# A change to a kernel

A Trainium2 kernel in raw Bass. Each change is traced through the code before it is run; then its result is given, and at the end why.

## The inputs

From the reference program:

~~~python
kernel_name = 'mk_gnn_preln_d4_gnn_r8_636a00'
~~~

The reference program's inputs, by name, type and shape:

~~~text
x: float32 [6250, 128]
src: int32 [106250]
dst: int32 [106250]
edge_attr3_4x1: float32 [106250, 4, 1]
edge_type_64: int32 [106250]
edge_weight1: float32 [106250, 1]
L0_gnn_W_self0: float32 [128, 128]
L0_gnn_W_neigh0: float32 [128, 128]
L0_gnn_b0: float32 [128]
L0_gnn_W_self1: float32 [128, 128]
L0_gnn_W_neigh1: float32 [128, 128]
L0_gnn_b1: float32 [128]
L0_gnn_W_self2: float32 [128, 128]
L0_gnn_W_neigh2: float32 [128, 128]
L0_gnn_b2: float32 [128]
L1_gnn_coeffs_t: float32 [3]
L1_gnn_lin_weight: float32 [3, 128, 128]
L1_gnn_lin_bias: float32 [3, 128]
L1_gnn_att_src: float32 [3, 1, 4, 32]
L1_gnn_att_dst: float32 [3, 1, 4, 32]
L3_gnn_weight: float32 [16, 128, 128]
L3_gnn_w_comp: float32 [64, 16]
L3_gnn_h_bias: float32 [128]
L3_gnn_loop_weight: float32 [128, 128]
~~~

## The kernel

This version passes the check below. Parts that the changes do not touch are left out, as marked.

~~~python
from contextlib import ExitStack
import concourse.bass as bass
from concourse import mybir
F32 = mybir.dt.float32
BF16 = mybir.dt.bfloat16
I32 = mybir.dt.int32
ALU = mybir.AluOpType
ACT = mybir.ActivationFunctionType
AX = mybir.AxisListType.X
P = 128
NODES = 6250
FEAT = 128
HEADS = 4
HC = FEAT // HEADS
EDGES = 106250
RELS = 64
BASES = 16
COEFS = 3
BLOCKS = -(-NODES // P)
LAST = NODES - (BLOCKS - 1) * P
ROWS = BLOCKS * P
EP = P
EC = -(-EDGES // EP)
CT = 10
CU = 6
CHUNKS = -(-EC // (CT * CU)) * CU
CI = CHUNKS // CU
CB = CT * BLOCKS
EW = CHUNKS * CT
SU = 10
SI = -(-EC // SU)
SPARE = EP * EC - EDGES
LIVE = EC - SPARE
PART_RUNS = [(0, 112), (112, P - 1)]
UNROLL = 16
HALF = UNROLL // 2
MAX_TILES = (EDGES + BLOCKS * P) // P
TILES = -(-MAX_TILES // UNROLL) * UNROLL
ITERS = TILES // UNROLL
RING = 4
W = 8
AUX = FEAT + HEADS
GB = 7
GI = BLOCKS // GB
BIG = float(2.0 ** 100)
TINY = float(2.0 ** -126)
LN_EPS = 1e-5
SLOPE = 0.2
assert 0 <= SPARE < EC and CI * CU * CT == EW and EC <= EW and GB * GI == BLOCKS
assert TILES % 8 == 0 and TILES // 8 <= P and CB <= 512
SUMS = ["sage0 F", "sage1 F", "sage2 F", "gat F",
        "rk0 F", "rk0 R", "rk1 F", "rk1 R", "rk2 F", "rk2 R", "rk3 F", "rk3 R", "rel F"]
SCALED = SUMS[3:]
ROWS_NAMED = ["sage0 F", "rk0 F", "rk0 R", "rel F"]
QUAD = 4
QUADS = TILES // QUAD
QRING = 4
WINDOW = 8
WINDOWS = TILES // WINDOW
SLOTS = 9
SLOT_BANKS = 3
PAD_BLOCKS = 44
assert TILES % PAD_BLOCKS == 0 and PAD_BLOCKS < BLOCKS
SUM_WORDS = (BLOCKS + SLOTS - 1) * AUX
WHOLE = [(0, BLOCKS)]
SEVENTHS = [(n * GB, (n + 1) * GB) for n in range(GI)]
THIRDS = [(0, 17), (17, 33), (33, BLOCKS)]
TABLES = {"sage0": WHOLE, "sage1": SEVENTHS, "sage2": SEVENTHS, "gat": SEVENTHS, "peak": WHOLE,
          "rk0": WHOLE, "rk1": THIRDS, "rk2": THIRDS, "rk3": THIRDS}
PAUSES = {"sage0 F": 5, "sage1 F": 4, "sage2 F": 14, "peak F": SI - 23}
def gnn_kernel(nc, x, src, dst, edge_attr, edge_type, edge_weight, W_self0, W_neigh0, b0, W_self1,
               W_neigh1, b1, W_self2, W_neigh2, b2, coeffs, lin_weight, lin_bias, att_src, att_dst,
               rel_weight, w_comp, h_bias, loop_weight, out):
    with ExitStack() as ctx:
        def sb(name, shape, dt=F32):
            return ctx.enter_context(nc.sbuf_tensor(name, shape, dt))
        def sem(name):
            return ctx.enter_context(nc.semaphore(name))
        def dram(name, shape, dt=F32):
            return nc.dram_tensor(name, shape, dt, kind="Internal").ap()
# ... lines 81 to 89 left out
        X = sb("X", [P, BLOCKS, FEAT])
        H = sb("H", [P, BLOCKS, FEAT])
        work = sb("work", [P, 2 * SUM_WORDS])
        K = work[:, 0:BLOCKS * FEAT].rearrange("p (b f) -> p b f", f=FEAT)
        sums_flat = {"R": work[:, 0:SUM_WORDS], "F": work[:, SUM_WORDS:]}
        SUM_OF = {key: flat.rearrange("p (b f) -> p b f", f=AUX)[:, 0:BLOCKS, :] for key, flat in sums_flat.items()}
        ACC, ACC_R = SUM_OF["F"], SUM_OF["R"]
        lists = {"F": sb("list_F", [P, TILES, W]), "R": sb("list_R", [P, TILES, W])}
        rows_of_list = {"F": sb("rows_F", [P, TILES], I32), "R": sb("rows_R", [P, TILES], I32)}
        slot_of = {"F": sb("slot_F", [1, TILES], I32), "R": sb("slot_R", [1, TILES], I32)}
        rows = sb("rows", [P, UNROLL, AUX])
        onehot = sb("onehot", [P, UNROLL, P])
        iota_i = sb("iota_i", [P, P], I32)
        part_i = sb("part_i", [P, 1], I32)
        iota = sb("iota", [P, P])
# ... lines 105 to 119 left out
        PEAK = sb("PEAK", [P, BLOCKS, HEADS])
        ADM = sb("ADM", [P, BLOCKS, 2 * HEADS])
        REC = sb("REC", [P, BLOCKS, HEADS])
# ... lines 123 to 139 left out
        PARTS = 3
        NV = PARTS * 2 * HEADS
        groups_bf = hflat[:, 0:2 * RING * P].bitcast(BF16)
        onehot4 = groups_bf[:, 0:2 * RING * P].rearrange("p (s t e) -> p s t e", s=2, t=RING)
        member4 = groups_bf[:, 2 * RING * P:].rearrange("p (s t e) -> p s t e", s=2, t=RING)
        at = 2 * RING * P
        ADM_PARTS = hflat[:, at:at + BLOCKS * NV // 2].bitcast(BF16).rearrange("p (b k h) -> p b k h", b=BLOCKS, k=PARTS)
# ... lines 147 to 152 left out
        W_REL = work[:, 0:RELS * FEAT]
        W_MIX = work[:, 2048:2048 + RELS * FEAT]
        K_LAST = work[:, 8704:8704 + BLOCKS * FEAT].rearrange("p (b f) -> p b f", f=FEAT)
        SQ = 4 * 512
        stage = lists["R"][:, :, :].rearrange("p t w -> p (t w)")[:, 0:3 * SQ].rearrange("p (s n) -> p s n", s=3)
        bases_sb = work[0:BASES, 2048 + RELS * FEAT:2048 + RELS * FEAT + 4096].rearrange("b (i o) -> b i o", o=32)
        def place(at, n, dt=F32, p=EP):
            v = work[0:p, at:at + n]
            return v if dt == F32 else v.bitcast(dt)
# ... lines 162 to 171 left out
        earlier, ones, zeros = (work[:, at:at + n // 2].bitcast(BF16) for at, n in ((EW * 15, P), (EW * 15 + 64, P), (EW * 15 + 128, 512)))
# ... lines 173 to 175 left out
        member_bf = work[0:EP, 850:850 + CU * CB // 2].bitcast(BF16).rearrange("p (s n) -> p s n", s=CU)
        rank_t = work[0:EP, 2330:2330 + CB]
        carry = work[:, 2830:2830 + BLOCKS]
        small = work[:, 2880:2880 + 5 * BLOCKS].rearrange("p (k b) -> p k b", k=5)
        small_i = work[:, 3150:3150 + BLOCKS].bitcast(I32)
        tile_no_i = work[:, 11060:11068].bitcast(I32)
        tile_no = work[:, 11068:11076]
        tile_blk = work[:, 11076:11084]
        tile_blk_i = work[:, 11084:11092].bitcast(I32)
        tile_slot = work[:, 11092:11100]
        tile_bank = work[:, 11500:11516].rearrange("p (k j) -> p k j", k=2)
        tile_slot_i = work[:, 11516:11524].bitcast(I32)
        tile_cmp = work[:, 11100:11100 + 8 * BLOCKS].rearrange("p (t b) -> p t b", b=BLOCKS)
        ps = ctx.enter_context(nc.psum_tensor("ps", [P, 8, 512], F32))
        half_of = [ps[:, SLOT_BANKS * n:SLOT_BANKS * (n + 1), :] for n in range(2)]
        raw_blank = sem("raw_blank")
        spare_ready = sem("spare_ready")
        raw_loaded = sem("raw_loaded")
        weights_loaded = sem("weights_loaded")
        x_loaded = sem("x_loaded")
        iotas = sem("iotas")
        consts = sem("consts")
        pads_ready = sem("pads_ready")
        pads_written = sem("pads_written")
# ... lines 200 to 230 left out
        share_members = sem("share_members")
        rows_turned = sem("rows_turned")
# ... lines 233 to 260 left out
        def quads_before(name):
            return QUADS * SUMS.index(name)
        def windows_before(name):
            return WINDOWS * SUMS.index(name)
        def quad_of_rows(q):
            return rows[:, q % QRING * QUAD:(q % QRING + 1) * QUAD, :].rearrange("p t f -> p (t f)")
        def quad_there(name, q):
            return 16 * (1 if name == "gat F" else QUAD) * (q // QRING + 1)
        def table_at(eng, name):
            eng.wait_ge(table_written, 16 * parts_through(name))
        def parts_through(name):
            names = list(TABLES)
            return sum(len(TABLES[other]) for other in names[:names.index(name) + 1])
        def blocks_of_tiles(engine, t):
            _, values = nc.values_load_multi_w_load_instructions(
                block_of[0:1, t:t + UNROLL], engines=(engine,), min_val=0, max_val=BLOCKS - 1,
                skip_runtime_bounds_check_because="each is a count of BLOCKS - 1 comparisons")
            return values
        def blocks_of_body(engine, i):
            _, values = nc.values_load_multi_w_load_instructions(
                block_of[0:1, bass.ds(i * UNROLL, UNROLL)], engines=(engine,), min_val=0, max_val=BLOCKS - 1,
                skip_runtime_bounds_check_because="each is a count of BLOCKS - 1 comparisons")
            return values
        def firsts_of(engine, key, w, n):
            _, values = nc.values_load_multi_w_load_instructions(
                slot_of[key][0:1, w * WINDOW:(w + n) * WINDOW].rearrange("o (w j) -> o w j", j=WINDOW)[:, :, 0], engines=(engine,),
                min_val=0, max_val=(BLOCKS - 1) * AUX,
                skip_runtime_bounds_check_because="each is AUX times a count of BLOCKS - 1 comparisons")
            return values
        def slots_of(engine, key, w):
            _, values = nc.values_load_multi_w_load_instructions(
                slot_of[key][0:1, w * WINDOW + 1:(w + 1) * WINDOW], engines=(engine,),
                min_val=0, max_val=2 * 512 + AUX,
                skip_runtime_bounds_check_because="each block has a tile, so that eight tiles in a row are of eight blocks in a row at most")
            return values
        block = ctx.enter_context(nc.Block())
        @block.sync
        def _(sp):
# ... lines 299 to 311 left out
            for k, key in enumerate("FR"):
                sp.wait_ge(blocks_ready, k + 1)
                sp.dma_start(slot_dram[key].rearrange("(p j) -> p j", j=8), tile_slot_i[0:TILES // 8, :]).then_inc(blocks_written, 16)
                if key == "F":
                    sp.dma_start(block_dram.rearrange("(p j) -> p j", j=8), tile_blk_i[0:TILES // 8, :]).then_inc(blocks_written, 16)
                sp.wait_ge(blocks_written, 32 if key == "F" else 48)
                sp.dma_start(slot_of[key][:, :], slot_dram[key].rearrange("(o t) -> o t", o=1)).then_inc(blocks_loaded, 16)
            def load_list(k, key):
                for q in range(SU):
                    sp.wait_ge(scattered[q], 16 * len(range(q, EC, SU)) * (k + 1))
                sp.dma_start(lists[key][:, :, :].rearrange("p t w -> p (t w)"),
                             list_dram[key][0:P * TILES, :].rearrange("(p t) w -> p (t w)", p=P)).then_inc(list_loaded, 16)
            n = 0
            for name, parts in TABLES.items():
# ... lines 326 to 337 left out
                if name == "peak":
# ... lines 339 to 342 left out
                    for q in range(QUADS):
                        if q < QRING:
                            sp.wait_ge(spilled[q], 16 * (QUADS // QRING))
                        else:
                            sp.wait_ge(quad_summed, quads_before("gat F") + q - QRING + 1)
                        sp.dma_start(quad_of_rows(q), gat_rows[q]).then_inc(quad_landed["gat F"][q % QRING], 16)
                if name == "sage0":
                    for q in range(4):
# ... lines 351 to 379 left out
        def _(pool):
            nc.gpsimd.iota(iota_i[:, :], pattern=[[1, P]], base=0, channel_multiplier=0).then_inc(iotas, 1)
            nc.gpsimd.iota(part_i[:, :], pattern=[[0, 1]], base=0, channel_multiplier=1).then_inc(iotas, 1)
            nc.gpsimd.iota(tile_no_i, pattern=[[1, 8]], base=0, channel_multiplier=8).then_inc(iotas, 1)
            nc.gpsimd.iota(rows_of_list["F"][:, :], pattern=[[0, TILES // PAD_BLOCKS], [P, PAD_BLOCKS]], base=0, channel_multiplier=1).then_inc(iotas, 1)
            nc.gpsimd.iota(spare_i, pattern=[[1, SPARE]], base=LIVE, channel_multiplier=EC).then_inc(iotas, 1)
            def scatter(key, c):
                pool.indirect_dma_start(out=list_dram[key], out_offset=bass.IndirectOffsetOnAxis(ap=to_row[key][:, c:c + 1], axis=0),
                                        in_=lists[key][0:EP, c, :], in_offset=None).then_inc(scattered[c % SU], 16)
            pool.wait_ge(pads_written, 32)
            for c in range(EC):
                if c % (CU * CT) == 0:
                    pool.wait_ge(records_ready, c // (CU * CT) + 1)
                if c == LIVE:
                    pool.wait_ge(spare_ready, 1)
                scatter("F", c)
            def gathers(name, from_table):
                key, n0 = name[-1], quads_before(name)
                for q in range(QUADS):
                    if n0 + q >= QRING:
                        pool.wait_ge(quad_summed, n0 + q - QRING + 1)
                    for s in range(QUAD):
                        t = q * QUAD + s
                        pool.indirect_dma_start(out=rows[:, t % UNROLL, 0:FEAT], out_offset=None, in_=from_table,
                                                in_offset=bass.IndirectOffsetOnAxis(ap=rows_of_list[key][:, t:t + 1], axis=0)
                                                ).then_inc(quad_landed[name][q % QRING], 16)
            def peak_gathers():
                for q in range(QUADS):
                    if q >= QRING:
                        pool.wait_ge(spilled[q % QRING], 16 * (q // QRING))
                        pool.wait_ge(alphas_moved, q - QRING + 1)
                    for s in range(QUAD):
                        t = q * QUAD + s
                        pool.indirect_dma_start(out=rows[:, t % UNROLL, :], out_offset=None, in_=gat_table,
                                                in_offset=bass.IndirectOffsetOnAxis(ap=rows_of_list["F"][:, t:t + 1], axis=0)
                                                ).then_inc(peak_landed[q % QRING], 16)
# ... lines 416 to 438 left out
        def _(act):
# ... lines 440 to 450 left out
            def store_window(key, w, m0, firsts):
                act.wait_ge(window_summed, m0 + w + 1)
                nc.scalar.copy(sums_flat[key][:, bass.ds(firsts[w % 10], SLOTS * AUX)].rearrange("p (k f) -> p k f", k=SLOT_BANKS),
                               half_of[w % 2][:, :, 0:SLOTS * AUX // SLOT_BANKS]).then_inc(window_stored, 1)
            def store_windows(name):
                key, m0 = name[-1], windows_before(name)
                for w in range(WINDOWS):
                    if w % 10 == 0:
                        firsts = firsts_of(mybir.EngineType.Activation, key, w, 10)
                    store_window(key, w, m0, firsts)
            def root_of(k):
                act.wait_ge(variance, k + 1)
                nc.scalar.sqrt(stat[:, 2, :], stat[:, 1, :]).then_inc(root, 1)
            def peak_pass():
                for q in range(QUADS):
                    act.wait_ge(alphas_moved, q + 1)
                    if q >= 2:
                        act.wait_ge(peak_summed, q - 1)
                    for t in range(q * QUAD, (q + 1) * QUAD):
                        for h in range(HEADS - 1):
                            ins = nc.scalar.mul(diag[:, t % (2 * QUAD), h, :], ident[:, :], share[:, t, h:h + 1])
                        ins.then_inc(diag_ready, 1)
            def share_and_sums():
                m0 = windows_before("gat F")
                for i in range(ITERS + 2):
                    for g in range(UNROLL // RING):
                        if i < ITERS:
                            act.wait_ge(rows_turned, i * (UNROLL // RING) + g + 3)
                            nc.scalar.copy(member4[:, g % 2, :, :].rearrange("p t e -> p (t e)"), ps[:, 7, :]).then_inc(turned_copied, 1)
                        if g == 0 and 1 <= i <= ITERS:
                            act.wait_ge(shares_raw, i)
# ... lines 482 to 487 left out
            def copy_turned(k):
                c = GI * k
                for g in range(GI):
                    act.wait_ge(dense_turned, c + g + 1)
                    if g >= 2:
                        act.wait_ge(dense_out, c + g - 1)
                    for n in range(2 if k < 3 else 1):
                        ins = nc.scalar.copy(turned[g % 2][n][:, :, :].rearrange("p g f -> p (g f)"),
                                             ps[:, 2 * n:2 * n + 2, :].rearrange("p k f -> p (k f)")[:, 0:GB * P])
                    ins.then_inc(dense_copied, 1)
# ... lines 498 to 512 left out
            for g in range(GI):
                act.wait_ge(dense_turned, GI * 4 + g + 1)
                nc.scalar.copy(H[:, g * GB:(g + 1) * GB, :].rearrange("p g f -> p (g f)"),
                               ps[:, g % 4 * 2:g % 4 * 2 + 2, :].rearrange("p k f -> p (k f)")[:, 0:GB * P]).then_inc(dense_copied, 1)
            store_windows("rel F")
        class Steps:
            def __init__(self, dve):
                self.dve, self.n, self.reg, self.per = dve, 0, None, 0
            def __call__(self, ins, wait=True):
                self.n += 1
                ins.then_inc(step, 1)
                if wait:
                    self.dve.wait_ge(step, self.n if self.reg is None else self.reg * self.per + (self.n - self.skipped))
            def enter(self, reg, per, start=0):
                self.reg, self.per, self.n0, self.skipped = reg, per, self.n, per * start
            def leave(self, trips):
                assert self.n - self.n0 == self.per, (self.n - self.n0, self.per)
                self.n = self.n0 + self.per * trips
                self.reg = None
        @block.vector
        def _(dve):
            v = nc.vector
            def move(into, of):
                return v.tensor_scalar(into, of, 1.0, None, ALU.mult)
            st = Steps(dve)
            dve.sem_inc(chunk_ranked, 2)
            dve.sem_inc(fetch_read, 1)
            for view, n, at in ((src_i, 1, ROWS), (dst_i, 1, ROWS), (type_i, 1, 0), (norm_f, 1, 0.0), (attr_f, HEADS, 0.0)):
                v.memset(view[:, LIVE * n:], at).then_inc(raw_blank, 1)
            dve.wait_ge(iotas, 5)
            st(v.tensor_copy(iota[:, :], iota_i[:, :]), False)
            st(v.tensor_copy(iota_bf[:, :], iota_i[:, :]), False)
            st(v.tensor_copy(part[:, :], part_i[:, :]), False)
            st(v.tensor_copy(tile_no, tile_no_i))
            v.tensor_scalar(ident[:, :], iota[:, :], part[:, 0:1], None, ALU.is_equal).then_inc(consts, 1)
            v.tensor_scalar(earlier[:, :], iota[:, :], part[:, 0:1], None, ALU.is_gt).then_inc(consts, 1)
            v.memset(ones[:, :], 1.0).then_inc(consts, 1)
            v.memset(zeros[:, :], 0.0).then_inc(consts, 1)
            v.memset(naught[:, :], 0.0).then_inc(consts, 1)
            st(v.tensor_scalar(valid[:, :], part[:, :], float(LAST), None, ALU.is_lt), False)
            st(v.memset(X[:, BLOCKS - 1, :], 0.0), False)
            for key in "FR":
                st(v.memset(lists[key][:, :, :], 0.0))
                st(v.tensor_copy(lists[key][:, :, 0], rows_of_list["F"][:, :]), False)
                if key == "F":
                    st(v.tensor_scalar(lists[key][:, :, 1], rows_of_list["F"][:, :], float(RELS), None, ALU.mult), False)
# ... lines 559 to 563 left out
            def blocks_of_nodes(key, near):
                st(v.tensor_scalar(key_t, near, 7, None, ALU.arith_shift_right))
                st(v.tensor_copy(hi_f[key], key_t))
            def records():
                st(v.tensor_tensor(self_f, src_i, dst_i, ALU.is_equal))
                for key, near, far in (("F", dst_i, src_i), ("R", src_i, dst_i)):
# ... lines 570 to 576 left out
                    st(v.tensor_tensor(rec[:, :, 0], pos_all, far, ALU.add))
                    st(v.tensor_copy(rec[:, :, 3:3 + HEADS], attr_f.rearrange("p (c h) -> p c h", h=HEADS)))
                rec = lists["F"][0:EP, 0:EW, :]
                st(v.scalar_tensor_tensor(out=rec[:, :, 1], in0=src_i, scalar=float(RELS), in1=type_i, op0=ALU.mult, op1=ALU.add))
                st(v.tensor_copy(rec[:, :, 7], norm_f))
            def members(key, i, t, m0):
                dve.wait_ge(chunk_summed, i * CU + (m0 + t + 1))
                hi = hi_f[key][:, bass.ds(i * CU * CT + t * CT, CT)].unsqueeze(2).to_broadcast([EP, CT, BLOCKS])
                v.tensor_tensor(member_bf[:, t, :].rearrange("p (c b) -> p c b", b=BLOCKS), hi,
                                iota[0:EP, 0:BLOCKS].unsqueeze(1).to_broadcast([EP, CT, BLOCKS]),
                                ALU.is_equal).then_inc(chunk_members, 1)
            blocks_of_nodes("F", dst_i)
            for k, key in enumerate("FR"):
                m0 = 2 * k * CHUNKS
                with dve.Fori(0, CI) as i:
                    for t in range(CU):
                        members(key, i, t, m0)
                if k == 0:
                    dve.wait_ge(pads_written, 32)
                    records()
                dve.wait_ge(counts_closed, k + 1)
                st(v.tensor_reduce(small[:, 0, :], ps[:, 6, 0:CB].rearrange("p (c b) -> p b c", b=BLOCKS), AX, ALU.add))
                st(v.tensor_scalar(small_i, small[:, 0, :], float(P - 1), None, ALU.add))
                st(v.tensor_scalar(small_i, small_i, 7, None, ALU.arith_shift_right))
# ... lines 601 to 623 left out
                v.tensor_copy(tile_slot_i, tile_slot).then_inc(blocks_ready, 1)
                m0 += CHUNKS
                with dve.Fori(0, CI) as i:
                    st.enter(i, 3 * CU + 3)
                    for t in range(CU):
                        members(key, i, t, m0)
                    for t in range(CU):
                        dve.wait_ge(chunk_summed, i * CU + (m0 + t + 1 + CU))
                        rank3 = rank_t.rearrange("p (c b) -> p c b", b=BLOCKS)
                        st(v.tensor_tensor(rank3, ps[0:EP, t % 3, 0:CB].rearrange("p (c b) -> p c b", b=BLOCKS),
                                           carry[0:EP, :].unsqueeze(1).to_broadcast([EP, CT, BLOCKS]), ALU.add))
                        st(v.tensor_tensor(rank_t, rank_t, member_bf[:, t, :], ALU.mult))
                        st(v.tensor_reduce(pos_f[:, t * CT:(t + 1) * CT], rank3, AX, ALU.add), False)
                        v.tensor_tensor(carry, carry, ps[:, 3 + t % 3, 0:BLOCKS], ALU.add).then_inc(chunk_ranked, 1)
                        dve.wait_ge(chunk_ranked, i * CU + (k * CHUNKS + t + 1 + 2))
                    st(v.tensor_copy(key_n, pos_f))
                    st(v.tensor_scalar(key_q, key_n, 7, None, ALU.arith_shift_right))
                    st(v.tensor_scalar(key_n, key_n, P - 1, None, ALU.bitwise_and))
                    v.scalar_tensor_tensor(out=to_row[key][:, bass.ds(i * CU * CT, CU * CT)], in0=key_n, scalar=float(TILES),
                                           in1=key_q, op0=ALU.mult, op1=ALU.add).then_inc(records_ready, 1)
                    st.leave(CI)
# ... lines 645 to 660 left out
            def name_rows(key, word):
                if word == 1:
                    v.tensor_copy(rows_of_list[key][:, :], lists[key][:, :, 1]).then_inc(rows_named, 1)
                else:
                    v.tensor_copy(rows_of_list[key][:, :], lists[key][:, :, 0]).then_inc(rows_named, 1)
            def wide(a):
                return a.unsqueeze(2).to_broadcast([P, BLOCKS, FEAT])
            def heads(a):
                return a.rearrange("p b (h c) -> p (b h) c", c=HC)
            def over_heads(a):
                return a.rearrange("p b h -> p (b h)").unsqueeze(2).to_broadcast([P, BLOCKS * HEADS, HC])
            def norm_relu(k, K=K, parts=()):
# ... lines 673 to 679 left out
                st(v.reciprocal(stat[:, 3, :], stat[:, 2, :]))
                for lo, hi in parts:
                    v.scalar_tensor_tensor(out=H[:, lo:hi, :], in0=H[:, lo:hi, :], scalar=0.0,
                                           in1=stat[:, 3, lo:hi].unsqueeze(2).to_broadcast([P, hi - lo, FEAT]), op0=ALU.max, op1=ALU.mult).then_inc(dense_in, 1)
                if parts:
                    return None
                return v.scalar_tensor_tensor(out=H[:, :, :], in0=H[:, :, :], scalar=0.0, in1=wide(stat[:, 3, :]), op0=ALU.max, op1=ALU.mult)
            def members_of_window(name, w):
                m0, L = windows_before(name), lists[name[-1]]
                if m0 + w >= 2:
                    dve.wait_ge(window_stored, m0 + w - 1)
                for q in (2 * w, 2 * w + 1):
                    slots = slice(q % QRING * QUAD, (q % QRING + 1) * QUAD)
                    v.tensor_tensor(onehot[:, slots, :], iota[:, :].unsqueeze(1).to_broadcast([P, QUAD, P]),
                                    L[:, q * QUAD:(q + 1) * QUAD, 2].unsqueeze(2).to_broadcast([P, QUAD, P]),
                                    ALU.is_equal).then_inc(quad_members, 1)
            def scale_quad(name, q, weights, aux):
                slots, tiles = slice(q % QRING * QUAD, (q % QRING + 1) * QUAD), slice(q * QUAD, (q + 1) * QUAD)
                dve.wait_ge(quad_landed[name][q % QRING], quad_there(name, q))
                if aux is not None:
                    st(move(rows[:, slots, FEAT:AUX], aux[:, tiles, :]), False)
                at = rows[:, slots, 0:FEAT]
                if weights is None:
                    v.tensor_tensor(at, at, lists[name[-1]][:, tiles, 7].unsqueeze(2).to_broadcast([P, QUAD, FEAT]), ALU.mult).then_inc(quad_scaled, 1)
                else:
                    at = at.rearrange("p t (h c) -> p t h c", c=HC)
                    v.tensor_tensor(at, at, weights[:, tiles, :].unsqueeze(3).to_broadcast([P, QUAD, HEADS, HC]), ALU.mult).then_inc(quad_scaled, 1)
            def sums_begin(name):
                v.memset(SUM_OF[name[-1]][:, 0, :], 0.0).then_inc(sums_clear, 1)
                members_of_window(name, 0)
            def sums_end(name):
                dve.wait_ge(window_stored, windows_before(name) + WINDOWS)
            def block_sums(name, weights=None, aux=None):
                sums_begin(name)
                for w in range(WINDOWS):
                    if name in SCALED:
                        scale_quad(name, 2 * w, weights, aux)
                    if w + 1 < WINDOWS:
                        members_of_window(name, w + 1)
                    if name in SCALED:
                        scale_quad(name, 2 * w + 1, weights, aux)
                sums_end(name)
            def dense(k):
                pair, c = k < 3, GI * k
                def mean_of(g):
                    blocks = slice(g * GB, (g + 1) * GB)
                    if g >= 2:
                        dve.wait_ge(dense_turned, c + g - 1)
                    v.tensor_tensor(means[g % 2][:, :, :], ACC[:, blocks, 0:FEAT],
                                    rdeg[:, blocks].unsqueeze(2).to_broadcast([P, GB, FEAT]), ALU.mult).then_inc(dense_in, 1)
                if pair:
                    mean_of(0)
# ... lines 732 to 752 left out
            for g in range(FEAT // 8):
                dve.wait_ge(rel_mixed, g + 1)
                v.tensor_copy(W_MIX.rearrange("p (r o) -> p o r", o=FEAT)[:, g * 8:(g + 1) * 8, :],
                              ps[:, 6 + g % 2, :].rearrange("p (o r) -> p o r", r=RELS)).then_inc(rel_copied, 1)
            dve.wait_ge(list_loaded, 16)
            st(v.tensor_copy(rows_of_list["F"][:, :], lists["F"][:, :, 1]))
            v.tensor_scalar(rows_of_list["F"][:, :], rows_of_list["F"][:, :], 6, None, ALU.arith_shift_right).then_inc(rows_named, 1)
            st(v.memset(rows[:, :, FEAT:], 1.0), False)
            dve.wait_ge(rel_kept, 16)
            for k in range(3):
                block_sums(f"sage{k} F")
                if k == 0:
                    st(v.tensor_scalar(rdeg[:, :], ACC[:, :, FEAT], 1.0, None, ALU.max))
                    st(v.reciprocal(rdeg[:, :], rdeg[:, :]))
                table_at(dve, f"sage{k}")
                dense(k)
            st(v.tensor_tensor(X[:, :, :], X[:, :, :], H[:, :, :], ALU.add))
            st(norm_relu(1))
            dense(3)
            for vec, into in ((a_src, PEAK[:, :, :]), (a_dst, ADM[:, :, 0:HEADS])):
                st(v.tensor_tensor(K, H[:, :, :], vec[:, :].unsqueeze(1).to_broadcast([P, BLOCKS, FEAT]), ALU.mult))
                st(v.tensor_reduce(into, K.rearrange("p b (h c) -> p b h c", c=HC), AX, ALU.add))
            v.memset(peak_tile[:, 0, 1:2], 0.0).then_inc(table_ready, 1)
# ... lines 776 to 779 left out
            def peak_largest(q, j, blk):
                dve.wait_ge(peak_read, q + 1)
                if q or j:
                    dve.wait_ge(peak_added, q * QUAD + j)
                at = ADM[:, bass.ds(blk, 1), HEADS:].rearrange("p b h -> p (b h)")
                v.tensor_tensor(at, at, peak4[:, q % 2, j * HEADS:(j + 1) * HEADS], ALU.max).then_inc(peak_added, 1)
            def peak_operands(q, between):
                slots, tiles = slice(q % 2 * QUAD, (q % 2 + 1) * QUAD), slice(q * QUAD, (q + 1) * QUAD)
                node = lists["F"][:, tiles, 2].unsqueeze(2).to_broadcast([P, QUAD, P])
                numbers = iota[:, :].unsqueeze(1).to_broadcast([P, QUAD, P])
                dve.wait_ge(peak_landed[q % QRING], 16 * QUAD * (q // QRING + 1))
                move(share[:, tiles, :], rows[:, q % QRING * QUAD:(q % QRING + 1) * QUAD, FEAT:AUX]).then_inc(alphas_moved, 1)
                v.tensor_tensor(onehot[:, slots, :], numbers, node, ALU.is_equal).then_inc(peak_members, 1)
                between(0)
                v.tensor_tensor(absent[:, slots, :], numbers, node, ALU.not_equal).then_inc(peak_members, 1)
                between(1)
                dve.wait_ge(alphas_moved, q + 1)
                v.tensor_tensor(diag[:, slots, HEADS - 1, :], ident[:, :].unsqueeze(1).to_broadcast([P, QUAD, P]),
                                share[:, tiles, HEADS - 1].unsqueeze(2).to_broadcast([P, QUAD, P]), ALU.mult).then_inc(peak_members, 1)
                between(2)
            def peaks_of(q):
                dve.wait_ge(peak_summed, q + 1)
                v.tensor_reduce(peak4[:, q % 2, :], ps[:, q % 2 * QUAD:(q % 2 + 1) * QUAD, :].rearrange("p k (h e) -> p (k h) e", h=HEADS),
                                AX, ALU.max).then_inc(peak_read, 1)
# ... lines 804 to 806 left out
                def between(j):
                    if q >= 2:
                        peak_largest(q - 2, j, blk[(q - 2) % QRING * QUAD + j])
# ... lines 810 to 813 left out
            for q in (QUADS - 2, QUADS - 1):
                for j in range(QUAD):
                    peak_largest(q, j, blk[q % QRING * QUAD + j])
                if q == QUADS - 2:
                    peaks_of(QUADS - 1)
            dve.wait_ge(peak_added, TILES)
            table_at(dve, "peak")
            st(v.tensor_tensor(PEAK[:, :, :], ADM[:, :, HEADS:], ADM[:, :, 0:HEADS], ALU.add))
            st(v.scalar_tensor_tensor(out=ADM[:, :, HEADS:], in0=PEAK[:, :, :], scalar=SLOPE, in1=PEAK[:, :, :], op0=ALU.mult, op1=ALU.max))
            st(v.tensor_copy(ident_bf, ident[:, :]), False)
            st(v.tensor_copy(ADM_PARTS[:, :, 0, :], ADM[:, :, :]))
            st(v.tensor_tensor(adm_rest, ADM[:, :, :], ADM_PARTS[:, :, 0, :], ALU.subtract))
            st(v.tensor_copy(ADM_PARTS[:, :, 1, :], adm_rest))
            st(v.tensor_tensor(adm_rest, adm_rest, ADM_PARTS[:, :, 1, :], ALU.subtract))
            st(v.tensor_copy(ADM_PARTS[:, :, 2, :], adm_rest))
            def members_of(i, g):
                dve.wait_ge(rows_turned, i * (UNROLL // RING) + g + 1)
                v.tensor_tensor(onehot4[:, g % 2, :, :], iota[:, :].unsqueeze(1).to_broadcast([P, RING, P]),
                                lists["F"][:, i * UNROLL + g * RING:i * UNROLL + (g + 1) * RING, 2].unsqueeze(2).to_broadcast([P, RING, P]),
                                ALU.is_equal).then_inc(share_members, 1)
            def exponents(i):
                dve.wait_ge(fetched, i + 1)
                v.tensor_copy(parts16.rearrange("p t k h -> p (t k h)"), ps[:, 6, 0:UNROLL * NV]).then_inc(fetch_read, 1)
                dve.wait_ge(fetch_read, i + 2)
                st(v.tensor_tensor(adm16, parts16[:, :, 2, :], parts16[:, :, 1, :], ALU.add))
                st(v.tensor_tensor(adm16, adm16, parts16[:, :, 0, :], ALU.add))
                dve.wait_ge(shares_exp, i + 1)
                st(v.tensor_tensor(alpha16[:, 0, :, :], share[:, i * UNROLL:(i + 1) * UNROLL, :], adm16[:, :, 0:HEADS], ALU.add))
                st(v.scalar_tensor_tensor(out=alpha16[:, 1, :, :], in0=alpha16[:, 0, :, :], scalar=SLOPE, in1=alpha16[:, 0, :, :], op0=ALU.mult, op1=ALU.max))
                st(v.tensor_tensor(alpha16[:, 1, :, :], alpha16[:, 1, :, :], adm16[:, :, HEADS:], ALU.subtract))
                v.tensor_scalar(alpha16[:, 1, :, :], alpha16[:, 1, :, :], 0.0, None, ALU.min).then_inc(shares_raw, 1)
            for i in range(ITERS + 2):
# ... lines 846 to 850 left out
                for g in range(UNROLL // RING):
# ... lines 852 to 857 left out
                    if k >= 0 and g % 2 == 0 and 2 * k + g // 2 + 1 < WINDOWS:
                        members_of_window("gat F", 2 * k + g // 2 + 1)
            sums_end("gat F")
            st(v.tensor_scalar(REC[:, :, :], ACC[:, :, FEAT:AUX], 1e-16, None, ALU.add))
            st(v.reciprocal(REC[:, :, :], REC[:, :, :]))
            st(v.tensor_copy(H[:, :, :], ACC[:, :, 0:FEAT]))
            st(v.tensor_tensor(heads(H[:, :, :]), heads(H[:, :, :]), over_heads(REC[:, :, :]), ALU.mult))
            st(v.tensor_tensor(X[:, :, :], X[:, :, :], H[:, :, :], ALU.add))
            name_rows("F", 0)
            st(norm_relu(2))
            v.tensor_scalar(H[:, BLOCKS - 1, :], H[:, BLOCKS - 1, :], valid[:, 0:1], None, ALU.mult).then_inc(table_ready, 1)
            dve.wait_ge(table_ready, parts_through("rk0"))
            st(v.tensor_tensor(X[:, :, :], X[:, :, :], H[:, :, :], ALU.add))
            for k in range(4):
                if k:
                    table_at(dve, f"rk{k}")
                for key in "FR":
                    if k == 0 and key == "R":
                        dve.wait_ge(list_loaded, 32)
                        name_rows("R", 0)
                    attr = lists[key][:, :, 3:3 + HEADS]
                    block_sums(f"rk{k} {key}", weights=attr, aux=attr if k == 0 else None)
                n = AUX if k == 0 else FEAT
                for lo, hi in THIRDS:
                    A, count = ACC[:, lo:hi, 0:FEAT], hi - lo
# ... lines 883 to 900 left out
            for u in range(4):
                dve.wait_ge(rel_product, u + 1)
                if u == 3:
                    dve.wait_ge(rel_written[0], 16)
                v.tensor_copy(stage[:, u % 3, :], ps[:, 4 * (u % 2):4 * (u % 2) + 4, :].rearrange("p k f -> p (k f)")).then_inc(rel_staged, 1)
            def three_blocks(i, last):
                for n in range(12):
                    dve.wait_ge(rel_product, i * 12 + (5 + n))
                    dve.wait_ge(rel_written[(n + 1) % 3], i * 64 + 16 * ((4 + n) // 3))
                    v.tensor_copy(stage[:, (n + 1) % 3, :], ps[:, 4 * (n % 2):4 * (n % 2) + 4, :].rearrange("p k f -> p (k f)")).then_inc(rel_staged, 1)
                    if n % 4 == 3 and not last:
                        move(held[:, n // 4, :], H[:, bass.ds(i * 3 + (4 + n // 4), 1), :].rearrange("p b f -> p (b f)")).then_inc(block_held, 1)
            with dve.Fori(0, (BLOCKS - 1) // 3 - 1) as i:
                three_blocks(i, False)
            three_blocks((BLOCKS - 1) // 3 - 1, True)
            dve.wait_ge(rel_staged, 4 * BLOCKS)
            for g in range(GI):
                dve.wait_ge(dense_out, GI * 4 + g + 1)
                bank = g % 4 * 2
                v.tensor_tensor(H[:, g * GB:(g + 1) * GB, :], ps[:, bank:bank + 2, :].rearrange("p k f -> p (k f)")[:, 0:GB * P].rearrange("p (g f) -> p g f", f=FEAT),
                                bias[:, 4, :].unsqueeze(1).to_broadcast([P, GB, FEAT]), ALU.add).then_inc(loop_added, 1)
            dve.wait_ge(loop_added, GI)
            block_sums("rel F")
            for lo, hi in THIRDS:
                A, xv = ACC[:, lo:hi, 0:FEAT], X[:, lo:hi, :]
                st(v.tensor_tensor(A, A, H[:, lo:hi, :], ALU.add))
                v.scalar_tensor_tensor(out=xv, in0=A, scalar=0.0, in1=xv, op0=ALU.max, op1=ALU.add).then_inc(result_ready, 1)
        @block.tensor
        def _(pe):
            mm, tr = nc.tensor.matmul, nc.tensor.transpose
            pe.sem_inc(chunk_summed, CU)
            pe.sem_inc(rows_turned, 2)
            pe.wait_ge(consts, 5)
            for k in range(2):
                mm(ps[:, 6, 0:CB], ones[0:EP, :], zeros[0:EP, 0:CB], start=True, stop=False)
                with pe.Fori(0, CI) as i:
                    for t in range(CU):
                        pe.wait_ge(chunk_members, i * CU + (2 * k * CHUNKS + t + 1))
                        mm(ps[:, 6, 0:CB], ones[0:EP, :], member_bf[:, t, :], start=False, stop=False, skip_group_check=True).then_inc(chunk_summed, 1)
                mm(ps[:, 6, 0:CB], ones[0:EP, :], zeros[0:EP, 0:CB], start=False, stop=True).then_inc(counts_closed, 1)
                with pe.Fori(0, CI) as i:
                    for t in range(CU):
# ... lines 943 to 955 left out
            pe.wait_ge(gat_mixed, 4)
            tr(ps[:, 7, 0:FEAT], mean[:, 0, :], ident[:, :]).then_inc(gat_turned, 1)
            for g in range(FEAT // 8):
                pe.wait_ge(bases_loaded, 16 * (g // 4 + 1))
# ... lines 960 to 964 left out
            def sum_quad(name, w, second, width, offsets):
# ... lines 966 to 986 left out
                if second:
                    if m0 + w:
                        pe.wait_ge(window_stored, m0 + w)
                    mm(half[:, 0:width], ident[:, :], sums_flat[key][:, bass.ds(offsets["firsts"][w % 2], width)],
                       start=False, stop=True, skip_group_check=True).then_inc(window_summed, 1)
            def block_sums(name, width=FEAT):
                offsets = {}
                pe.wait_ge(sums_clear, SUMS.index(name) + 1)
                for w in range(WINDOWS):
                    for second in range(2):
                        sum_quad(name, w, second, width, offsets)
            def turn(dst_bank, of, j):
                return tr(ps[:, dst_bank + j // 4, (j % 4) * P:(j % 4 + 1) * P], of, ident[:, :])
# ... lines 1000 to 1042 left out
            for i in range(ITERS + 2):
                if i < ITERS:
                    blk = blocks_of_tiles(mybir.EngineType.PE, i * UNROLL)
                for g in range(UNROLL // RING):
                    if i < ITERS:
                        pe.wait_ge(share_members, i * (UNROLL // RING) + g + 1)
                        for t in range(RING):
                            ins = mm(ps[:, 7, t * P:(t + 1) * P], onehot4[:, g % 2, t, :], ident_bf, start=True, stop=True)
                        ins.then_inc(rows_turned, 1)
                    if i >= 2:
                        if i == 2 and g == 0:
                            pe.wait_ge(sums_clear, SUMS.index("gat F") + 1)
                        sum_quad("gat F", (i - 2) * 2 + g // 2, g % 2, AUX, offsets)
                    if i < ITERS:
                        pe.wait_ge(turned_copied, i * (UNROLL // RING) + g + 1)
                        if g == 0:
                            pe.wait_ge(fetch_read, i + 1)
# ... lines 1060 to 1077 left out
            def product(n, slot):
                q = n % 4
                for c in range(4):
                    ins = mm(ps[:, 4 * (n % 2) + c, :], held[:, slot, :],
                             W_REL[:, (4 * q + c) * 512:(4 * q + c + 1) * 512], start=True, stop=True)
                ins.then_inc(rel_product, 1)
# ... lines 1084 to 1103 left out
_INS = ["x", "src", "dst", "edge_attr3_4x1", "edge_type_64", "edge_weight1", "L0_gnn_W_self0", "L0_gnn_W_neigh0", "L0_gnn_b0",
# ... lines 1105 to 1107 left out
def kernel(**inputs):
# ... lines 1109 to 1114 left out
    for name in _INS:
        a = _np.ascontiguousarray(inputs[name])
        arrays[f"in_{name}_dram"] = a
        args.append(nc.dram_tensor(f"in_{name}_dram", a.shape, _mybir.dt.from_np(a.dtype), kind="ExternalInput").ap())
    args.append(nc.dram_tensor("out_0_dram", (NODES, FEAT), _mybir.dt.float32, kind="ExternalOutput").ap())
# ... lines 1120 to 1123 left out
~~~

## The check

Each version is built for the chip and then run in the instruction-level simulator with its race detector on. The run must end, and the outputs must be finite and agree with the reference within bounds. A version can fail by a data race, a semaphore race, a deadlock, NaN or inf, wrong values, a read of memory that it has not written, or a refusal by the build. The simulator fills memory that was never written with NaN and refuses most reads of bytes that still belong to an earlier tile. The race detector takes semaphore waits and drains, with what follows from them, as order. Queue order serves between TensorE's matmuls and transposes, except in the row-tile case below; on another engine it does not order a compute instruction's write after an earlier compute instruction's read, whatever the distance. It also counts as data races, when nothing orders them, two engines on one PSUM bank and 32-partition quadrant, reads included; two matmuls from different row tiles of one tiling mode into one bank and quadrant; and two Pool instructions in which different Q7 cores both read or both write the same 16 partitions, the cores being counted from each operand's start partition. A wait on an engine's compute instruction covers its earlier compute instructions. Most reads of SBUF or PSUM bytes last written under another tensor's name are refused, padding included.

## Change 1, to the kernel above

~~~diff
--- before.py
+++ after.py
@@ -187,6 +187,7 @@
         tile_slot_i = work[:, 11516:11524].bitcast(I32)
         tile_cmp = work[:, 11100:11100 + 8 * BLOCKS].rearrange("p (t b) -> p t b", b=BLOCKS)
         ps = ctx.enter_context(nc.psum_tensor("ps", [P, 8, 512], F32))
+        numbers_ps = ps[:, 7, 512 - P:512]
         half_of = [ps[:, SLOT_BANKS * n:SLOT_BANKS * (n + 1), :] for n in range(2)]
         raw_blank = sem("raw_blank")
         spare_ready = sem("spare_ready")
@@ -542,6 +543,7 @@
             dve.wait_ge(iotas, 5)
             st(v.tensor_copy(iota[:, :], iota_i[:, :]), False)
             st(v.tensor_copy(iota_bf[:, :], iota_i[:, :]), False)
+            st(v.tensor_copy(numbers_ps, iota_i[:, :]), False)
             st(v.tensor_copy(part[:, :], part_i[:, :]), False)
             st(v.tensor_copy(tile_no, tile_no_i))
             v.tensor_scalar(ident[:, :], iota[:, :], part[:, 0:1], None, ALU.is_equal).then_inc(consts, 1)
@@ -583,7 +585,7 @@
                 dve.wait_ge(chunk_summed, i * CU + (m0 + t + 1))
                 hi = hi_f[key][:, bass.ds(i * CU * CT + t * CT, CT)].unsqueeze(2).to_broadcast([EP, CT, BLOCKS])
                 v.tensor_tensor(member_bf[:, t, :].rearrange("p (c b) -> p c b", b=BLOCKS), hi,
-                                iota[0:EP, 0:BLOCKS].unsqueeze(1).to_broadcast([EP, CT, BLOCKS]),
+                                numbers_ps[0:EP, 0:BLOCKS].unsqueeze(1).to_broadcast([EP, CT, BLOCKS]),
                                 ALU.is_equal).then_inc(chunk_members, 1)
             blocks_of_nodes("F", dst_i)
             for k, key in enumerate("FR"):
@@ -630,9 +632,10 @@
                     for t in range(CU):
                         dve.wait_ge(chunk_summed, i * CU + (m0 + t + 1 + CU))
                         rank3 = rank_t.rearrange("p (c b) -> p c b", b=BLOCKS)
-                        st(v.tensor_tensor(rank3, ps[0:EP, t % 3, 0:CB].rearrange("p (c b) -> p c b", b=BLOCKS),
-                                           carry[0:EP, :].unsqueeze(1).to_broadcast([EP, CT, BLOCKS]), ALU.add))
-                        st(v.tensor_tensor(rank_t, rank_t, member_bf[:, t, :], ALU.mult))
+                        ahead = ps[0:EP, t % 3, 0:CB]
+                        ahead3 = ahead.rearrange("p (c b) -> p c b", b=BLOCKS)
+                        st(v.tensor_tensor(ahead3, ahead3, carry[0:EP, :].unsqueeze(1).to_broadcast([EP, CT, BLOCKS]), ALU.add))
+                        st(v.tensor_tensor(rank_t, ahead, member_bf[:, t, :], ALU.mult))
                         st(v.tensor_reduce(pos_f[:, t * CT:(t + 1) * CT], rank3, AX, ALU.add), False)
                         v.tensor_tensor(carry, carry, ps[:, 3 + t % 3, 0:BLOCKS], ALU.add).then_inc(chunk_ranked, 1)
                         dve.wait_ge(chunk_ranked, i * CU + (k * CHUNKS + t + 1 + 2))
@@ -686,11 +689,12 @@
                 return v.scalar_tensor_tensor(out=H[:, :, :], in0=H[:, :, :], scalar=0.0, in1=wide(stat[:, 3, :]), op0=ALU.max, op1=ALU.mult)
             def members_of_window(name, w):
                 m0, L = windows_before(name), lists[name[-1]]
+                numbers = iota[:, :] if name == "gat F" else numbers_ps
                 if m0 + w >= 2:
                     dve.wait_ge(window_stored, m0 + w - 1)
                 for q in (2 * w, 2 * w + 1):
                     slots = slice(q % QRING * QUAD, (q % QRING + 1) * QUAD)
-                    v.tensor_tensor(onehot[:, slots, :], iota[:, :].unsqueeze(1).to_broadcast([P, QUAD, P]),
+                    v.tensor_tensor(onehot[:, slots, :], numbers.unsqueeze(1).to_broadcast([P, QUAD, P]),
                                     L[:, q * QUAD:(q + 1) * QUAD, 2].unsqueeze(2).to_broadcast([P, QUAD, P]),
                                     ALU.is_equal).then_inc(quad_members, 1)
             def scale_quad(name, q, weights, aux):
@@ -759,6 +763,7 @@
             v.tensor_scalar(rows_of_list["F"][:, :], rows_of_list["F"][:, :], 6, None, ALU.arith_shift_right).then_inc(rows_named, 1)
             st(v.memset(rows[:, :, FEAT:], 1.0), False)
             dve.wait_ge(rel_kept, 16)
+            st(v.tensor_copy(numbers_ps, iota[:, :]))
             for k in range(3):
                 block_sums(f"sage{k} F")
                 if k == 0:
@@ -868,6 +873,7 @@
             v.tensor_scalar(H[:, BLOCKS - 1, :], H[:, BLOCKS - 1, :], valid[:, 0:1], None, ALU.mult).then_inc(table_ready, 1)
             dve.wait_ge(table_ready, parts_through("rk0"))
             st(v.tensor_tensor(X[:, :, :], X[:, :, :], H[:, :, :], ALU.add))
+            st(v.tensor_copy(numbers_ps, iota[:, :]))
             for k in range(4):
                 if k:
                     table_at(dve, f"rk{k}")
@@ -920,6 +926,7 @@
                 v.tensor_tensor(H[:, g * GB:(g + 1) * GB, :], ps[:, bank:bank + 2, :].rearrange("p k f -> p (k f)")[:, 0:GB * P].rearrange("p (g f) -> p g f", f=FEAT),
                                 bias[:, 4, :].unsqueeze(1).to_broadcast([P, GB, FEAT]), ALU.add).then_inc(loop_added, 1)
             dve.wait_ge(loop_added, GI)
+            st(v.tensor_copy(numbers_ps, iota[:, :]))
             block_sums("rel F")
             for lo, hi in THIRDS:
                 A, xv = ACC[:, lo:hi, 0:FEAT], X[:, lo:hi, :]
~~~

### Trace

1. The hunks, in order.
- H1: `numbers_ps = ps[:, 7, 512 - P:512]`, a view of `ps`: bank 7, columns 384..511, fp32, [128, 128].
- H2: a counted step copies `iota_i` (I32) into `numbers_ps` at startup, without a wait.
- H3: `members` reads `numbers_ps[0:128, 0:49]` (bank 7, columns 384..432) instead of `iota`.
- H4: the rank add writes in place into `ps[:, t % 3, 0:490]`. The multiply reads that bank and writes `rank_t`.
- H5: `members_of_window` reads `numbers_ps` for every name except "gat F".
- H6, H7, H8: counted, waited refills of `numbers_ps` from `iota`, placed before the sage sums, the rk sums and "rel F".

2. Legality. Constants: BLOCKS = 49, CB = 490, EC = 831, CHUNKS = 84, CI = 14, TILES = 880, WINDOWS = 110.
- The Trainium skill, "PSUM — Partial Sum Buffer", allows VectorE writes to PSUM in 4-byte dtypes and at most one tensor input from PSUM. All the new PSUM writes are fp32.
- H3 has `hi` (SBUF) and one PSUM input. The H4 add has `ahead3` (PSUM) and `carry` (SBUF). The H4 multiply has `ahead` (PSUM) and `member_bf` (SBUF). H5 has PSUM and `L` (SBUF).
- 490 columns fit one bank. The view keeps the name `ps` and adds no space. Every operand is legal.

3. Step counts.
- The four added `st` calls lie outside every `enter`/`leave` pair, and `Steps.n` counts them.
- The loop with `st.enter(i, 3 * CU + 3)` still has three steps per t, so per = 21 and the assert holds.
- H2 is followed by the `part` copy and `st(v.tensor_copy(tile_no, tile_no_i))`, which waits. That wait covers H2 before the first `members` read.
- H2's source is covered by `dve.wait_ge(iotas, 5)`.

4. H3: does TensorE touch bank 7 during the list phase?
- The count loop writes bank 6. VectorE reads the ranking results from banks 0..2 and 3..5.
- The first printed TensorE write of bank 7 is `tr(ps[:, 7, 0:FEAT], ...)` behind `pe.wait_ge(gat_mixed, 4)`, after both k loops.
- TensorE leaves those loops only after waiting on `chunk_members` from VectorE. The count loop prints this wait. The ranking loop body (lines 943 to 955) is left out, but VectorE's wait `chunk_summed >= i*CU + m0 + t + 1 + CU` implies it consumes each member set.
- The last `members` read therefore precedes the transpose, as far as printed. The values 0..48 in fp32 equal `iota`.

5. H4, same-engine order. The add waits (st), the multiply waits, the reduce does not. The `carry` update then increments `chunk_ranked` and VectorE waits on it. The reduce reads only `rank_t`, as before.

6. H4, against TensorE. Can the new write to bank t % 3 meet a matmul?
- Chunk t uses bank t % 3, and chunk t+3 reuses it. `chunk_ranked` starts at 2 and rises by one on the `carry` update, which follows both PSUM accesses and covers them.
- Trip k=0, i=0, t=0: wait `chunk_summed >= 84+0+1+6 = 91`, which is the preset 6, plus 84 counts, plus 1. After the update `chunk_ranked` = 3.
- Trip i=7, t=4: wait 42+84+4+7 = 137, bank 1.
- Last trip i=13, t=5: wait 78+84+12 = 174 = 6+168, bank 2.
- The old bank read sat in the first step; the new read sits one step later, still before the increment. The printed release signal `chunk_ranked` covers the write and the later read.
- Stale sums: the matmul flags for these banks are left out. VectorE's added `carry` would survive only if the next group accumulated, and earlier rank data already lay in those columns, so that group must overwrite for the ranks to be right. The arithmetic (rank + carry) × member is unchanged in fp32.

7. H6: who used bank 7 before this refill?
- The `rel_mixed` loop reads `ps[:, 6 + g % 2, :]` in full, so bank 7 was overwritten for odd g. The refill is needed.
- VectorE waited `rel_mixed >= 16`, covering TensorE's last write (g=15, bank 7) and the earlier transpose.
- VectorE's own read at g=15 increments `rel_copied` and is a write-after-read on one engine. Between that read and H6 stands `st(v.tensor_copy(rows_of_list["F"]...))`, which waits and covers earlier instructions. That line orders it.
- The reader of the `gat_turned` result in bank 7 is left out.

8. H5 during sage0..2. Does anything overwrite columns 384..511 between H6 and the end of sage2?
- Window sums use `half_of`, banks 0..2 and 3..5. ScalarE's `store_window` reads only those, so there is no second engine on bank 7.
- No refill follows `dense(0)` or `dense(1)`. `copy_turned` reads `ps[:, 2n:2n+2]` for n < 2, which is banks 0..3.
- The dense output is GB·P = 896 columns, two banks. The TensorE dense body (lines 1000 to 1042) and `sum_quad` are left out.
- Banks 4..7 are free for it. Columns 0..895 over banks 6 and 7 would end at bank 7 column 383, just below 384. Even then, a `start=True` clears bits and not data, by the same skill page.
- The remaining question would be order. `dense_out` is consumed by VectorE's `dense(k)` before the next `block_sums`, and TensorE's dense work follows `dense_in` from VectorE after `sums_end`. The printed lines show no overlap.

9. "gat F" and the peak pass. These write all of bank 7 (`ps[:, 7, t*P:(t+1)*P]`, and `peaks_of` uses banks 4..7). "gat F" keeps `iota`, so VectorE stays off bank 7 there.
- H7 against ScalarE's last `ps[:, 7, :]` copy: TensorE waits `turned_copied` for i = 54, g = 3 (value 220).
- It then sums windows up to 109 at i = 56. ScalarE stores them, and `sums_end("gat F")` waits on `window_stored`. The chain reaches VectorE before H7.

10. rk0..rk3. There are eight `block_sums` with no refill. The printed code between them works on `ACC` in SBUF. The next printed bank 7 users are `product` (banks 4..7) and the k=4 turns, which come after the rk loop. Their gating waits are left out. They depend on H, which VectorE produces after the last `sums_end`.

11. H8.
- `product` writes: VectorE waited on `rel_product` and then `rel_staged >= 196`.
- The loop matmuls and ScalarE's copy use bank `g % 4 * 2`, so g=3 uses banks 6 and 7 (columns 0..383 of bank 7).
- VectorE waits `dense_out >= 35` at g=6. Those matmuls consume ScalarE's copied H (the wait is left out), so the g=3 accesses of both engines come earlier.
- VectorE's own reads are covered by `dve.wait_ge(loop_added, GI)`, directly before H8.
- H8 waits, so `members_of_window("rel F", 0)` reads fresh numbers.

12. Weighing. No printed line leaves a new access unordered or a value stale. The riskiest new access is the bank 7 read in sage1 and sage2 after `dense` without a refill. The printed two-bank width of 896 columns stops at column 383, and the `dense_in`/`dense_out` handoffs keep the engines apart. Next in risk is H6, closed by the waited `rows_of_list` step. A bank 7 conflict in the unprinted lines remains possible but is not shown. The version is expected to pass.

Verdict before the run: it passes the check (chance of passing: 77 in 100).

### Result

The version passed the check. It also gave the right result on a Trainium2 chip.

## Why change 1 passed

A near version failed with a data race:

~~~text
PsumBankConflict: PSUM bank conflict (core 0): PE WRITE(ps) and the earlier DVE READ(ps) both use PSUM bank 6, partitions 0-31, and nothing orders them: the earlier instruction is DVE instruction #4003 and engine PE is only synchronized with DVE instructions through #4001.
Prior Instruction I-76175 : DVE TensorTensor wait:S[rows_turned]>=3 out=[dt.bfloat16@H_set:[[12544, 128], [1, 512]]] in=[dt.float32@ps_set+3456:[[4096, 128], [0, 4], [1, 128]], dt.float32@list_F_set+66:[[7040, 128], [8, 4], [0, 128]]] op=AluOpType.is_equal  update:S[share_members]++1
[cut]
~~~

From that version to this one:

~~~diff
--- before.py
+++ after.py
@@ -188,5 +188,4 @@
         tile_cmp = work[:, 11100:11100 + 8 * BLOCKS].rearrange("p (t b) -> p t b", b=BLOCKS)
         ps = ctx.enter_context(nc.psum_tensor("ps", [P, 8, 512], F32))
-        numbers_of = {"gat F": ps[:, 6, 512 - P:512]}
         numbers_ps = ps[:, 7, 512 - P:512]
         half_of = [ps[:, SLOT_BANKS * n:SLOT_BANKS * (n + 1), :] for n in range(2)]
@@ -691,5 +690,5 @@
             def members_of_window(name, w):
                 m0, L = windows_before(name), lists[name[-1]]
-                numbers = numbers_of.get(name, numbers_ps)
+                numbers = iota[:, :] if name == "gat F" else numbers_ps
                 if m0 + w >= 2:
                     dve.wait_ge(window_stored, m0 + w - 1)
@@ -827,5 +826,4 @@
             st(v.tensor_tensor(PEAK[:, :, :], ADM[:, :, HEADS:], ADM[:, :, 0:HEADS], ALU.add))
             st(v.scalar_tensor_tensor(out=ADM[:, :, HEADS:], in0=PEAK[:, :, :], scalar=SLOPE, in1=PEAK[:, :, :], op0=ALU.mult, op1=ALU.max))
-            st(v.tensor_copy(numbers_of["gat F"], iota[:, :]), False)
             st(v.tensor_copy(ident_bf, ident[:, :]), False)
             st(v.tensor_copy(ADM_PARTS[:, :, 0, :], ADM[:, :, :]))
@@ -836,5 +834,5 @@
             def members_of(i, g):
                 dve.wait_ge(rows_turned, i * (UNROLL // RING) + g + 1)
-                v.tensor_tensor(onehot4[:, g % 2, :, :], numbers_of["gat F"].unsqueeze(1).to_broadcast([P, RING, P]),
+                v.tensor_tensor(onehot4[:, g % 2, :, :], iota[:, :].unsqueeze(1).to_broadcast([P, RING, P]),
                                 lists["F"][:, i * UNROLL + g * RING:i * UNROLL + (g + 1) * RING, 2].unsqueeze(2).to_broadcast([P, RING, P]),
                                 ALU.is_equal).then_inc(share_members, 1)
~~~

The rule comes from the Trainium skill, "PSUM — Partial Sum Buffer", and the check repeats it: two engines must not use one bank and quadrant unordered, even on disjoint columns. The change could most easily have broken in the attention phase. There TensorE writes `ps[:, 7, t * P:(t + 1) * P]`, and `exponents` reads TensorE's fetch results from `ps[:, 6, 0:UNROLL * NV]`. Two things keep VectorE's comparisons out of PSUM in that phase: `numbers = iota[:, :] if name == "gat F" else numbers_ps`, and the `iota` read in `members_of`.

The near version put the numbers in `ps[:, 6, 512 - P:512]`. The message's input `ps_set+3456` is 6·512 + 384, which is that view. The named instruction waits `rows_turned>=3` and increments `share_members`, so it is `members_of(0, 2)`. The TensorE instruction is cut from the message. It is likely a fetch matmul into bank 6, columns 0..383 (16·24).

Before that fetch, TensorE's printed waits are `share_members`, `turned_copied` and `fetch_read`, which for g = 0 reach only `members_of(0, 0)`. `rows_turned` starts at 2, so VectorE runs ahead. The passing kernel has the same TensorE writes, but its comparison reads SBUF. Message and page agree; no chip run of the near version is shown.

The trace in hindsight. The forecast was right. Step 9 decided it: "gat F" keeps `iota`. It looked for conflicts on bank 7 alone and never examined TensorE's bank 6 writes, where the near version failed. Step 9's "VectorE stays off bank 7 there" holds for "gat F" only: in the peak pass `peaks_of` is VectorE's own read, of banks 4..7 for odd q.

Steps 4, 6, 7, 8, 10 and 11 rested on left-out lines. Step 8's placement of the dense output "over banks 6 and 7" was a guess, yet step 12 gave column 383 as one of its two closing facts.

The pass settles these doubts for the checker: `dense` left `numbers_ps` intact without a refill, the ranking matmuls were not spoiled by the in-place add, and no unprinted access to bank 7 conflicted.

To carry over. When a read-only VectorE operand moves from SBUF into spare columns of a PSUM bank, list for each phase every TensorE or ScalarE access to that bank, and find the wait that orders each read against them. Disjoint columns do not prevent a bank conflict.
